# A change to a kernel

A Trainium2 kernel in raw Bass. Each change is traced through the code before it is run; then its result is given, and at the end why.

## The inputs

From the reference program:

~~~python
kernel_name = 'mk_xattn_ffn_d1_seqx_r4_c5d6ed'
~~~

The reference program's inputs, by name, type and shape:

~~~text
x: float32 [4, 512, 256]
ctx_1024: float32 [4, 512, 256]
L0_xattn_wq: float32 [256, 256]
L0_xattn_bq: float32 [256]
L0_xattn_wk: float32 [256, 256]
L0_xattn_bk: float32 [256]
L0_xattn_wv: float32 [256, 256]
L0_xattn_bv: float32 [256]
L0_xattn_wo: float32 [256, 256]
L0_xattn_bo: float32 [256]
L0_ffn_positions: int32 [256]
L0_ffn_theta: float32 [32]
L0_ffn_gamma1: float32 [256]
L0_ffn_gamma2: float32 [256]
L0_ffn_q_w: float32 [256, 1024]
L0_ffn_q_b: float32 [1024]
L0_ffn_k_w: float32 [256, 1024]
L0_ffn_k_b: float32 [1024]
L0_ffn_v_w: float32 [256, 1024]
L0_ffn_v_b: float32 [1024]
L0_ffn_o_w: float32 [1024, 256]
L0_ffn_o_b: float32 [256]
L0_ffn_router_w: float32 [256, 31]
L0_ffn_router_b: float32 [31]
L0_ffn_sh_w1: float32 [256, 256]
L0_ffn_sh_b1: float32 [256]
L0_ffn_sh_w2: float32 [256, 256]
L0_ffn_sh_b2: float32 [256]
L0_ffn_re_w1: float32 [31, 256, 256]
L0_ffn_re_b1: float32 [31, 256]
L0_ffn_re_w2: float32 [31, 256, 256]
L0_ffn_re_b2: float32 [31, 256]
~~~

## The kernel

This version passes the check below. Parts that the changes do not touch are left out, as marked.

~~~python
from contextlib import ExitStack
import numpy as np
import concourse.bass as bass
from concourse import mybir
from concourse.alu_op_type import AluOpType as ALU
F32 = mybir.dt.float32
F32R = mybir.dt.float32r
BF16 = mybir.dt.bfloat16
F16 = mybir.dt.float16
I32 = mybir.dt.int32
U32 = mybir.dt.uint32
ACT = mybir.ActivationFunctionType
AX = mybir.AxisListType
P = 128
B, S, D = 4, 512, 256
TOK = B * S
TILES = TOK // P
SB = S // P
DC = D // P
H = 16
D1 = D // H
# ... lines 22 to 24 left out
E = 31
TOPK = 3
FF = 256
NT = (TOK * TOPK + E * (P - 1)) // P
# ... lines 29 to 54 left out
    def sem(self, name):
        self.sems.append(self.nc.alloc_semaphore(f"{self.tag}_{name}"))
        return self.sems[-1]
def interleaved(x):
    return x.rearrange("t d n -> d t n")
def project1(nc, c, t):
    a = Alloc(nc, "p1")
    with a.stack:
        x, ctx_in = (a.sb(n, [P, TILES, D]) for n in ("x", "ctx"))
        xl = a.sb("xl", [P, 2, SB, D])
        xT, cT = (a.sb(n, [P, DC, TOK]) for n in ("xT", "cT"))
        wq, wk, wv = (a.sb(n, [P, DC, D]) for n in ("wq", "wk", "wv"))
        bq, bq4, bk = (a.sb(n, [P, DC]) for n in ("bq", "bq4", "bk"))
        bv = a.sb("bv", [P, D])
# ... lines 69 to 73 left out
        tb = [a.ps(f"tb{i}") for i in range(4)]
# ... lines 75 to 88 left out
        def _(pool):
# ... lines 90 to 92 left out
            pool.affine_select(out=c.ident[:, :], in_=c.ident[:, :], compare_op=ALU.not_equal, fill=1.0, base=0,
                               pattern=[[-1, P]], channel_multiplier=1).then_inc(shaped, 1)
            for b in range(B):
                pool.memset(c.v1[:, SB * VROW * b:SB * VROW * (b + 1) + (P if b == B - 1 else 0)], 1.0).then_inc(ones_set, 1)
                if b == 0:
                    pool.wait_ge(filled, 2)
                    pool.affine_select(out=c.mask_qk[:, S - P:S], in_=c.mask_qk[:, S - P:S], compare_op=ALU.is_ge,
                                       fill=MASKED, base=0, pattern=[[-1, P]], channel_multiplier=1).then_inc(c.rows1, 1)
                    pool.iota(count[:, :], pattern=[[1, S]], base=0, channel_multiplier=0).then_inc(counted, 1)
# ... lines 102 to 109 left out
        def _(sp):
# ... lines 111 to 118 left out
            for u in range(4 * B):
# ... lines 120 to 125 left out
                if u == 8:
                    for i in range(4):
                        sp.wait_ge(c.stack_out[i], 32)
                    for pair in range(4):
                        load_pair(sp, c, t, pair)
        @block.scalar
        def _(act):
            for w, name, bias, arrived in ((wk, "k", bk, wk_in), (wv, "v", bv, wv_in), (wq, "q", bq, wq_in)):
                act.dma_start(w[:, :, :], t["L0_xattn_w" + name].rearrange("(k p) n -> p k n", p=P)).then_inc(arrived, 16)
                row = t["L0_xattn_b" + name]
                act.dma_start(bias[:, :], row.to_broadcast([P, D]) if name == "v" else row).then_inc(arrived, 16)
            def turned_ctx(b):
                for k in range(DC):
                    n = DC * b + k
                    act.wait_ge(c_turned, n + 1)
                    act.activation(cT[:, k, S * b:S * b + S], tb[n % 2][:, :], ACT.Copy).then_inc(c_copied, 1)
            def turned_x(b):
                for k in range(DC):
                    n = DC * b + k
                    act.wait_ge(x_turned, n + 1)
                    act.activation(xT[:, k, S * b:S * b + S], tb[2 + n % 2][:, :], ACT.Copy).then_inc(x_copied, 1)
# ... lines 147 to 191 left out
        def _(pe):
            def turned_ctx(b):
                pe.wait_ge(c_in[b], 16)
                for k in range(DC):
# ... lines 196 to 198 left out
                    for s in range(SB):
                        mm = pe.transpose(tb[n % 2][:, P * s:P * s + P], ctx_in[:, SB * b + s, P * k:P * k + P], c.ident[:, :])
                    mm.then_inc(c_turned, 1)
            def turned_x(b):
                pe.wait_ge(xl_ready, SB * (b + 1))
                for k in range(DC):
# ... lines 205 to 207 left out
                    for s in range(SB):
                        mm = pe.transpose(tb[2 + n % 2][:, P * s:P * s + P], xl[:, b % 2, s, P * k:P * k + P], c.ident[:, :])
# ... lines 210 to 218 left out
            def values(n):
                if n >= 2:
                    pe.wait_ge(v_full, 2 * (n - 1))
                for j in range(2):
                    tile = 2 * n + j
                    for k in range(DC):
                        mm = pe.matmul(vb[n % 2][:, D * j:D * j + D], cT[:, k, P * tile:P * tile + P], wv[:, k, :],
# ... lines 226 to 251 left out
        def _(dve):
# ... lines 253 to 303 left out
            def values(n):
# ... lines 305 to 308 left out
                for j in range(2):
                    tile = 2 * n + j
                    dve.tensor_add(c.v1[:, VROW * tile:VROW * tile + VROW].rearrange("p (h d) -> p h d", h=H)[:, :, 0:D1],
                                   vb[n % 2][:, D * j:D * j + D].rearrange("p (h d) -> p h d", d=D1),
# ... lines 313 to 340 left out
        self.sem, self.n = sem, 0
    def add(self, instruction, by=1):
# ... lines 343 to 354 left out
    dve.wait_ge(tick.sem, tick.add(dve.scalar_tensor_tensor(out=r[:, dst, :], in0=square, scalar=1.5, in1=y,
                                                            op0=ALU.add, op1=ALU.mult)))
def attention1(nc, c, t):
# ... lines 358 to 362 left out
    with a.stack:
# ... lines 364 to 387 left out
        def ge(eng, sem, n):
            if n > 0:
                eng.wait_ge(sem, n)
        @block.sync
        def _(sp):
            def load_stacks(n):
                for pair in range(max(FIRST, 2 * n), 2 * n + 2):
                    r = 2 * pair % 8
                    sp.wait_ge(st_done, 3 * (2 * pair - 7) + 3)
                    load_pair(sp, c, t, pair)
                    sp.dma_start(qm[KR:KR + 1, r:r + 2, :].bitcast(F32), zero).then_inc(c.loaded[pair % 4], 16)
# ... lines 399 to 411 left out
            def load_small():
                sp.dma_start(c.bv[:, :], t["L0_ffn_v_b"]).then_inc(c.bv_in, 16)
                sp.dma_start(c.wo[:, :, :], t["L0_xattn_wo"].rearrange("(k p) n -> p k n", p=P)).then_inc(c.small_in, 16)
                sp.dma_start(c.bo[:, :], t["L0_xattn_bo"].to_broadcast([P, D])).then_inc(c.small_in, 16)
                sp.dma_start(c.g1[:, :], t["L0_ffn_gamma1"].to_broadcast([P, D])).then_inc(c.small_in, 16)
# ... lines 417 to 431 left out
            for n in range(2, QUADS):
# ... lines 433 to 439 left out
                if n > SB:
                    least, some = TOK * TOPK // P + 3 * (n - SB - 1), 3
                    if least < NT:
                        rest = t["ye"].rearrange("(p n) d -> p n d", n=NT)[:, least:least + some, :]
                        sp.dma_start(rest, c.mask_qk[:, 0:D].rearrange("p (o d) -> p o d", o=1).to_broadcast([P, some, D]))\
# ... lines 445 to 457 left out
        def _(pool):
            def select(cols):
                pool.nop(nofuse=True)
                return pool.affine_select(out=cols, in_=cols, compare_op=ALU.is_ge, fill=0.0, base=0,
# ... lines 462 to 680 left out
        def ge(eng, sem, n):
            if n > 0:
                eng.wait_ge(sem, n)
# ... lines 684 to 872 left out
def project2(nc, c, t):
    a = Alloc(nc, "p2")
    with a.stack:
# ... lines 876 to 1009 left out
        def _(pe):
            def outputs(b):
                for i in range(SB):
                    n = SB * b + i
                    bank = op[i // 2]
                    for m in range(DC):
# ... lines 1016 to 1018 left out
                        mm = pe.matmul(bank[:, D * (i % 2):D * (i % 2) + D], oT[:, b % 2, m, P * i:P * i + P],
# ... lines 1020 to 1160 left out
def mix(nc, c, t):
    a = Alloc(nc, "mx")
    with a.stack:
        CH = W2 // P
        oT, ow = c.o2, c.ow
        ob, g2, sb2 = (a.sb(n, [P, D]) for n in ("ob", "g2", "sb2"))
        rb, sb1 = a.sb("rb", [P, E]), a.sb("sb1", [P, FF // P])
        rw = a.sb("rw", [P, DC, E])
        sw1, sw2 = a.sb("sw1", [P, DC, FF]), a.sb("sw2", [P, FF // P, D])
        ao, an = a.sb("ao", [P, 2, SB, D]), a.sb("an", [P, 2, SB, D])
# ... lines 1171 to 1175 left out
        idxf, top_d = a.sb("idxf", [P, TILES, TOPK]), a.sb("top_d", [P, TILES, TOPK])
        logit_d = a.sb("logit_d", [P, TILES, E])
        member = a.sb("member", [P, TILES, E], BF16)
        picked = ao[:, :, :, :].rearrange("p h s d -> p (h s d)")[:, 0:TOPK * TILES * E].rearrange("p (k i e) -> p k i e", k=TOPK, i=TILES)
        over, ntc, nt_all = a.sb("over", [E, TILES]), a.sb("ntc", [E, 1]), a.sb("nt_all", [E, P], BF16)
        upto, before = a.sb("upto", [E, E], BF16), a.sb("before", [E, TILES, E], BF16)
# ... lines 1182 to 1187 left out
        pos, part = a.sb("pos", [P, TOPK, TILES]), a.sb("part", [P, TOPK, TILES])
        RING = 8
        hot_row, hot_tile = a.sb("hot_row", [P, RING, P], F16), a.sb("hot_tile", [P, RING, NT], F16)
        of_tile, cmp, one_root = a.sb("of_tile", [P, 1]), a.sb("cmp", [P, E]), a.sb("one_root", [P, 1])
        rank_b, count_b, ct_b, row_b, ids_b = op[0], op[1], tp[1], tp[0], op[1]
        STEPS = TOPK * TILES
# ... lines 1194 to 1203 left out
        t_done, t_copied, l_mul, l_done, h_mul, h_done, y_mul, y_done, base_step, tick_s = (a.sem(n) for n in (
            "t_done", "t_copied", "l_mul", "l_done", "h_mul", "h_done", "y_mul", "y_done", "base_step", "tick"))
# ... lines 1206 to 1246 left out
        def _(act):
# ... lines 1248 to 1253 left out
            def load_x1(b):
                act.dma_start(c.base[:, SB * b:SB * b + SB, :], t["x1"][SB * b:SB * b + SB].rearrange("s p d -> p s d"))\
# ... lines 1256 to 1268 left out
            def post(b):
# ... lines 1270 to 1274 left out
                for m in range(FF // P):
# ... lines 1276 to 1278 left out
                    act.activation(hid[:, m, :], hp[m][:, :], ACT.Gelu, bias=sb1[:, m:m + 1]).then_inc(h_done, 1)
# ... lines 1280 to 1294 left out
        def _(pe):
# ... lines 1296 to 1305 left out
            def hidden(b):
                for k in range(DC):
                    pe.wait_ge(t_copied, DC * b + k + 1)
                    for m in range(FF // P):
                        if b and not k:
                            pe.wait_ge(h_done, 2 * (b - 1) + m + 1)
# ... lines 1312 to 1321 left out
            def shared(b):
                for j in range(2):
                    if b:
                        pe.wait_ge(y_done, 2 * (b - 1) + j + 1)
                    for i in (2 * j, 2 * j + 1):
                        for m in range(FF // P):
                            pe.wait_ge(h_done, 2 * b + m + 1)
                            mm = pe.matmul(yp[j][:, D * (i % 2):D * (i % 2) + D], hid[:, m, P * i:P * i + P], sw2[:, m, :],
# ... lines 1330 to 1342 left out
            for b in range(B):
                if b and b < B:
                    pe.wait_ge(ao_done, 2 * b)
                for m in range(CH):
# ... lines 1347 to 1352 left out
                    for i in range(SB):
                        mm = pe.matmul(op[i // 2][:, D * (i % 2):D * (i % 2) + D], oT[:, g, P * i:P * i + P],
# ... lines 1355 to 1377 left out
            for n in range(STEPS):
                pe.wait_ge(hot_done, n + 1)
                pe.matmul(ids_b[:, 0:NT], hot_row[:, n % RING, :], hot_tile[:, n % RING, :], start=(n == 0),
                          stop=(n == STEPS - 1)).then_inc(id_step, 1)
        @block.gpsimd
        def _(pool):
# ... lines 1384 to 1389 left out
            def tables():
                pool.iota(e_no[:, :], pattern=[[1, E]], base=0, channel_multiplier=0).then_inc(set_up, 1)
                pool.iota(j_no[:, :], pattern=[[P, TILES]], base=0, channel_multiplier=0).then_inc(set_up, 1)
                pool.iota(t_no[:, :], pattern=[[P, TILES]], base=0, channel_multiplier=1).then_inc(set_up, 1)
                pool.iota(row_no[:, :], pattern=[[1, P]], base=0, channel_multiplier=0).then_inc(set_up, 1)
                pool.iota(p_no[:, :], pattern=[[0, 1]], base=0, channel_multiplier=1).then_inc(set_up, 1)
# ... lines 1396 to 1398 left out
                pool.affine_select(out=upper[:, :], in_=upper[:, :], compare_op=ALU.is_gt, fill=0.0, base=0,
                                   pattern=[[1, P]], channel_multiplier=-1).then_inc(set_up, 1)
                pool.affine_select(out=upto[:, :], in_=upto[:, :], compare_op=ALU.is_ge, fill=0.0, base=0,
                                   pattern=[[1, E]], channel_multiplier=-1).then_inc(set_up, 1)
                pool.affine_select(out=before[:, :, :], in_=before[:, :, :], compare_op=ALU.is_gt, fill=0.0, base=0,
# ... lines 1404 to 1409 left out
        def _(dve):
# ... lines 1411 to 1418 left out
            def norm(b):
                cols = slice(SB * b, SB * b + SB)
                dve.wait_ge(squared, SB * (b + 1))
                dve.tensor_scalar(r2[:, 0, cols], ssum[:, cols], 1.0 / D, EPS, ALU.mult, ALU.add).then_inc(root_asked, 1)
# ... lines 1423 to 1428 left out
            def base(b):
                tiles = c.base[:, SB * b:SB * b + SB, :]
                dve.wait_ge(x1_in[b], 16)
                dve.tensor_tensor(tiles, tiles, sb2[:, :].rearrange("p (o d) -> p o d", o=1).to_broadcast([P, SB, D]), ALU.add)\
# ... lines 1433 to 1440 left out
                                  tp[0][:, 0:32 * SB].rearrange("p (i e) -> p i e", e=32)[:, :, 0:E],
                                  rb[:, :].rearrange("p (o e) -> p o e", o=1).to_broadcast([P, SB, E]), ALU.add).then_inc(l_done, 1)
            def shared(b):
                dve.wait_ge(base_step, 3 * (b + 1))
                for j in range(2):
                    tiles = flat(c.base[:, SB * b + 2 * j:SB * b + 2 * j + 2, :])
                    dve.wait_ge(y_mul, 2 * b + j + 1)
                    dve.tensor_add(tiles, tiles, yp[j][:, :]).then_inc(y_done, 1)
            def then(instruction):
                dve.wait_ge(tick_s, tick.add(instruction))
            def choose(b):
                cols = slice(SB * b, SB * b + SB)
                dve.wait_ge(l_done, b + 1)
                for i in range(SB * b, SB * b + SB):
                    k = tick.add(dve.max(top[:, i, :], c.logits[:, i, :]))
                dve.wait_ge(tick_s, k)
                for i in range(SB * b, SB * b + SB):
                    k = tick.add(dve.max_index(idx[:, i, :], top[:, i, :], c.logits[:, i, :]))
                dve.wait_ge(tick_s, k)
                then(dve.tensor_copy(idxf[:, cols, :], idx[:, cols, 0:TOPK]))
                for k in range(TOPK):
                    n = tick.add(dve.tensor_tensor(c.oh[:, k, cols, :], over_tiles(e_nof[:, :], SB), over_experts(idxf[:, cols, k], SB),
                                                   ALU.is_equal))
                dve.wait_ge(tick_s, n)
                then(dve.tensor_add(member[:, cols, :], c.oh[:, 0, cols, :], c.oh[:, 1, cols, :]))
                dve.tensor_add(member[:, cols, :], member[:, cols, :], c.oh[:, 2, cols, :]).then_inc(member_done, 1)
                dve.tensor_tensor(top_d[:, cols, :], top[:, cols, 0:TOPK], top[:, cols, 0:1].to_broadcast([P, SB, TOPK]), ALU.subtract)
                dve.tensor_tensor(logit_d[:, cols, :], c.logits[:, cols, :], top[:, cols, 0:1].to_broadcast([P, SB, E]), ALU.subtract)\
                   .then_inc(spread_in, 1)
            dve.wait_ge(set_up, SETS)
            for dst, source in ((e_nof, e_no), (j_nof, j_no), (t_nof, t_no), (row_noh, row_no), (p_nof, p_no)):
                dve.tensor_copy(dst[:, :], source[:, :]).then_inc(numbers, 1)
            dve.wait_ge(numbers, 5)
            for b in range(B):
                if b:
                    base(b - 1)
                    logits(b - 1)
                outputs(b)
                norm(b)
                if b:
                    shared(b - 1)
                    choose(b - 1)
            base(B - 1)
            logits(B - 1)
            choose(B - 1)
            dve.wait_ge(counted, 1)
            then(dve.tensor_tensor(over[:, :], count_b[0:E, 0:1].to_broadcast([E, TILES]), j_nof[0:E, :], ALU.is_gt))
            then(dve.tensor_reduce(ntc[:, :], over[:, :], AX.X, ALU.add))
            dve.tensor_copy(nt_all[:, :], ntc[:, :].to_broadcast([E, P])).then_inc(nt_ready, 1)
            dve.wait_ge(totals, 1)
            then(dve.tensor_scalar(cmp[:, :], ct_b[:, 0:E], p_nof[:, 0:1], None, ALU.is_le))
            then(dve.tensor_reduce(of_tile[:, :], cmp[:, :], AX.X, ALU.add))
            dve.tensor_scalar(of_tile[:, :], of_tile[:, :], float(E - 1), None, ALU.min).then_inc(tile_of, 1)
            dve.tensor_copy(c.experts[:, P - 1:P], ct_b[0:1, E - 1:E]).then_inc(slots_known, 1)
            dve.wait_ge(placed, 1)
            dve.wait_ge(base_step, 3 * B)
            ranks = rank_b[:, 0:TILES * E].rearrange("p (i e) -> p i e", e=E)
            for k in range(TOPK):
                n = tick.add(dve.tensor_tensor(picked[:, k, :, :], c.oh[:, k, :, :], ranks, ALU.mult))
            dve.wait_ge(tick_s, n)
            then(dve.tensor_reduce(pos[:, :, :], picked[:, :, :, :], AX.X, ALU.add))
            then(dve.tensor_scalar(part[:, :, :], pos[:, :, :], 1.0 / P, (P - 1) / (2.0 * P), ALU.mult, ALU.subtract))
            then(dve.tensor_scalar(c.tile_no[:, :, :], part[:, :, :], ROUNDER, ROUNDER, ALU.add, ALU.subtract))
            then(dve.scalar_tensor_tensor(out=c.row[:, :, :], in0=c.tile_no[:, :, :], scalar=-float(P), in1=pos[:, :, :],
                                          op0=ALU.mult, op1=ALU.add))
            for n in range(STEPS):
                k, i = n // TILES, n % TILES
                if n >= RING:
                    dve.wait_ge(id_step, n - RING + 1)
                dve.tensor_scalar(hot_row[:, n % RING, :], row_noh[:, :], c.row[:, k, i:i + 1], None, ALU.is_equal)
                dve.tensor_scalar(hot_tile[:, n % RING, :], row_noh[:, 0:NT], c.tile_no[:, k, i:i + 1], t_nof[:, i:i + 1],
                                  ALU.is_equal, ALU.mult).then_inc(hot_done, 1)
            dve.wait_ge(rowed, 1)
            dve.tensor_copy(c.experts[:, 0:NT], row_b[0:1, 0:NT]).then_inc(slots_known, 1)
            dve.wait_ge(id_step, STEPS)
            dve.tensor_copy(c.ids[:, :], ids_b[:, 0:NT]).then_inc(slots_known, 1)
            dve.wait_ge(slots_known, 3)
def experts(nc, c, t, out):
    a = Alloc(nc, "ex")
    with a.stack:
# ... lines 1521 to 1527 stand in the diff
        w1 = a.sb("w1", [P, 2, DC * FF + MC])
        xT, hid = a.sb("xT", [P, 2, DC, P]), a.sb("hid", [P, 2, MC, P])
        ysb = a.sb("ysb", [P, YR, D])
        gate, gateT = c.logits, c.ow[0:E, :, :].rearrange("p k n -> p (k n)")
        b2 = a.sb("b2", [E, D])
        tot, inv, slotf = a.sb("tot", [P, TILES]), a.sb("inv", [P, TILES]), a.sb("slotf", [P, TOPK, TILES])
        tb, hb, yb, bb = ([a.ps(f"{n}{i}") for i in range(2)] for n in ("tb", "hb", "yb", "bb"))
        gathered = [a.sem(f"gathered{i}") for i in range(XR)]
        stored = [a.sem(f"stored{i}") for i in range(YR)]
# ... lines 1537 to 1547 stand in the diff
        def tile(n):
            return 0 <= n < NT
        @block.gpsimd
        def _(pool):
            for n in range(NT):
                ge(pool, turned, n - XR + 1)
                pool.indirect_dma_start(out=xg[:, n % XR, :], out_offset=None, in_=t["an"],
                                        in_offset=bass.IndirectOffsetOnAxis(ap=c.ids[:, n:n + 1], axis=0)).then_inc(gathered[n % XR], 16)
            tiles = pool.value_load(c.experts[0:1, P - 1:P], min_val=TOK * TOPK // P, max_val=NT)
            pool.wait_ge(ye_done, tiles)
            pool.wait_ge(gate_ready, 1)
            pool.nop(nofuse=True)
            for i in range(TILES):
                if i == FREE:
                    pool.wait_ge(turned, NT)
                ge(pool, summed, ADDS * (i - RING + 1))
                for k in range(TOPK):
                    pool.indirect_dma_start(out=y[:, i % RING, k, :], out_offset=None, in_=t["ye"],
                                            in_offset=bass.IndirectOffsetOnAxis(ap=c.slots[:, k, i:i + 1], axis=0))\
                        .then_inc(fetched[i % RING], 16)
        @block.sync
        def _(sp):
            sp.dma_start(b2[:, :], t["L0_ffn_re_b2"]).then_inc(b2_in, 16)
            sp.wait_ge(c.ye_set, 16 * 10)
            for n in range(NT + 2):
                if tile(n):
                    sp.wait_ge(y_copied, n + 1)
                    sp.dma_start(ye[n], ysb[:, n % YR, :]).then_inc(stored[n % YR], 16)
                if n >= 2:
                    sp.wait_ge(stored[(n - 2) % YR], 16 * ((n - 2) // YR + 1))
                    sp.nop(nofuse=True).then_inc(ye_done, 1)
            for i in range(TILES):
                sp.wait_ge(summed, ADDS * (i + 1))
                sp.dma_start(out[i // SB, P * (i % SB):P * (i % SB) + P, :], c.base[:, i, :]).then_inc(out_s, 16)
            sp.wait_ge(out_s, 16 * TILES)
        @block.tensor
        def _(pe):
            for r in range(NT + 2):
                if tile(r):
                    pe.wait_ge(gathered[r % XR], 16 * (r // XR + 1))
                    ge(pe, x_copied, r - 1)
                    for k in range(DC):
                        mm = pe.transpose(tb[r % 2][:, P * k:P * k + P], xg[:, r % XR, P * k:P * k + P], c.ident[:, :])
                    mm.then_inc(turned, 1)
                n = r - 1
                if tile(n):
                    pe.wait_ge(x_copied, n + 1)
                    pe.wait_ge(w_copied, n + 1)
                    ge(pe, h_done, n - 1)
                    for m in range(MC):
                        for k in range(DC):
                            mm = pe.matmul(hb[n % 2][:, P * m:P * m + P], w1[:, n % 2, FF * k + P * m:FF * k + P * m + P],
                                           xT[:, n % 2, k, :], start=(k == 0), stop=(k == DC - 1))
                    mm.then_inc(h_mul, 1)
                n = r - 2
                if tile(n):
                    if n == 0:
                        pe.wait_ge(c.w2_in, 16 * MC * B)
                    e = pe.value_load(c.experts[0:1, n:n + 1], min_val=0, max_val=E - 1)
                    pe.wait_ge(h_done, n + 1)
                    ge(pe, y_copied, n - 1)
                    for m in range(MC):
                        mm = pe.matmul(yb[n % 2][:, 0:D], hid[:, n % 2, m, :], c.w2[:, bass.ds(e, 1), m, :],
                                       start=(m == 0), stop=(m == MC - 1))
                    mm.then_inc(y_mul, 1)
            pe.wait_ge(gate_ready, 1)
            pe.wait_ge(x_copied, NT)
            for b in range(B):
                ge(pe, g_copied, b - 1)
                for i in range(SB):
# ... lines 1618 to 1627 stand in the diff
                n = r - 1
                if tile(n):
                    act.wait_ge(h_mul, n + 1)
                    ge(act, y_mul, n - 1)
                    for m in range(MC):
                        mm = act.activation(hid[:, n % 2, m, :], hb[n % 2][:, P * m:P * m + P], ACT.Gelu,
                                            bias=w1[:, n % 2, DC * FF + m:DC * FF + m + 1])
                    mm.then_inc(h_done, 1)
                n = r - 2
                if tile(n):
                    act.wait_ge(y_mul, n + 1)
                    ge(act, stored[n % YR], 16 * (n // YR))
                    act.activation(ysb[:, n % YR, :], yb[n % 2][:, 0:D], ACT.Copy).then_inc(y_copied, 1)
            for b in range(B):
                act.wait_ge(g_turned, b + 1)
                act.activation(gateT[:, S * b:S * b + S], tb[b % 2][0:E, :], ACT.Copy).then_inc(g_copied, 1)
        @block.vector
        def _(dve):
            def gate_part(r):
                if r < TOPK:
                    dve.tensor_tensor(picked[:, r, :, :], c.oh[:, r, :, :], c.gates[:, :, r:r + 1].to_broadcast([P, TILES, E]), ALU.mult)\
                       .then_inc(picked_k, 1)
                elif r == TOPK:
                    dve.wait_ge(picked_k, TOPK)
                    dve.tensor_add(gate[:, :, :], picked[:, 0, :, :], picked[:, 1, :, :]).then_inc(picked_k, 1)
                elif r == TOPK + 1:
                    dve.wait_ge(picked_k, TOPK + 1)
                    dve.tensor_add(gate[:, :, :], gate[:, :, :], picked[:, 2, :, :]).then_inc(gate_ready, 1)
            def close_mix(r):
                dve.wait_ge(closing, r)
                if r < 2:
                    half = c.base[:, TILES - SB + 2 * r:TILES - SB + 2 * r + 2, :].rearrange("p i d -> p (i d)")
                    dve.tensor_add(half, half, c.last[r]).then_inc(closing, 1)
                elif r == 2:
                    dve.tensor_reduce(tot[:, :], c.ex[:, :, :], AX.X, ALU.add).then_inc(closing, 1)
                elif r == 3:
                    dve.reciprocal(inv[:, :], tot[:, :]).then_inc(closing, 1)
                elif r == 4:
                    dve.tensor_tensor(c.gates[:, :, 0:TOPK], c.top_ex[:, :, :],
                                      inv[:, :].rearrange("p (i o) -> p i o", o=1).to_broadcast([P, TILES, TOPK]), ALU.mult)\
                       .then_inc(closing, 1)
                elif r == 5:
                    dve.scalar_tensor_tensor(out=slotf[:, :, :], in0=c.row[:, :, :], scalar=float(NT), in1=c.tile_no[:, :, :],
                                             op0=ALU.mult, op1=ALU.add).then_inc(closing, 1)
                elif r == 6:
                    dve.tensor_copy(c.slots[:, :, :], slotf[:, :, :]).then_inc(closing, 1)
            dve.wait_ge(c.w1_in, 16 * c.w1_loads)
            for r in range(NT):
                e = dve.value_load(c.experts[0:1, r:r + 1], min_val=0, max_val=E - 1)
                ge(dve, h_done, r - 1)
                dve.tensor_copy(w1[:, r % 2, :], c.w1[:, bass.ds(e, 1), :].rearrange("p o n -> p (o n)")).then_inc(w_copied, 1)
                dve.wait_ge(turned, r + 1)
                dve.tensor_copy(xT[:, r % 2, :, :].rearrange("p k n -> p (k n)"), tb[r % 2][:, 0:DC * P]).then_inc(x_copied, 1)
                if 1 <= r <= 7:
                    close_mix(r - 1)
                if r == 8:
                    dve.wait_ge(closing, 7)
# ... lines 1685 to 1698 stand in the diff
         "L0_ffn_o_b", "L0_ffn_router_w", "L0_ffn_router_b", "L0_ffn_sh_w1", "L0_ffn_sh_b1", "L0_ffn_sh_w2",
         "L0_ffn_sh_b2", "L0_ffn_re_w1", "L0_ffn_re_b1", "L0_ffn_re_w2", "L0_ffn_re_b2"]
def program(nc, t, out):
    def scratch(name, shape, dt=F32):
        t[name] = nc.dram_tensor(name, shape, dt).ap()
    scratch("qs1", (B * H, 2, D1, S))
    scratch("ks1", (B * H, D1, 2, S))
    scratch("o1", (QUADS, 4, 32, S))
    scratch("qs2", (QUADS, 2, 2, P, S))
    scratch("ks2", (QUADS, 2, 2, P, S))
    scratch("vs2", (QUADS, S, 4 * D2))
    scratch("r2", (B * H // 8, 8 * SB, P))
    scratch("an", (TOK, D))
    scratch("ye", (P * NT, D))
    scratch("s1", (QUADS, 4, S))
    scratch("r1", (QUADS, 4, S))
    scratch("x1", (TILES, P, D))
    scratch("xn", (TILES, P, D))
    c = Alloc(nc, "keep")
    c.keep = c
    with c.stack:
        c.w1_loads = DC * B + 1
        c.w1_in, c.w2_in, c.wqkv_in = c.sem("w1_in"), c.sem("w2_in"), c.sem("wqkv_in")
        c.small_in, c.o_scaled, c.ow_in = (c.sem(n) for n in ("small_in", "o_scaled", "ow_in"))
        c.ye_set = c.sem("ye_set")
        c.stack_out = [c.sem(f"stack_out{i}") for i in range(4)]
        c.u_out = [c.sem(f"u_out{i}") for i in range(4)]
        c.v2_out, c.resid_out = ([c.sem(f"{n}{i}") for i in range(2)] for n in ("v2_out", "resid_out"))
        c.ident = c.sb("ident", [P, P])
        c.ident_r = c.sb("ident_r", [P, P], F32R)
        c.mask_qk = c.sb("mask_qk", [P, S])
        rope = Alloc(nc, "rope")
        with rope.stack:
            c.cos, c.sin, c.cos_q, c.sin_q = (rope.sb(n, [P, S]) for n in ("cos", "sin", "cos_q", "sin_q"))
            c.oT = rope.sb("oT", [P, 2, DC, S])
            c.rot = rope.sb("rot", [P, 4, 2, S])
            c.vout = rope.sb("vout", [P, W2 + TILES * VROW + P])
            c.v1, c.x1 = c.vout[:, W2:], c.vout[:, 0:2 * W2].rearrange("p (b s d) -> p b s d", b=2, s=SB)
            c.qm1, c.km1 = rope.sb("qm1", [P, 8, S], F32R), rope.sb("km1", [P, 8, S], F32R)
            c.rows1, c.loaded = rope.sem("rows1"), [rope.sem(f"loaded{i}") for i in range(4)]
            project1(nc, c, t)
            c.wqkv = rope.sb("wqkv", [P, 3, DC, W2])
            c.wh, c.wl = (rope.sb(n, [P, 2, DC, W2], F32R) for n in ("wh", "wl"))
            c.xn, c.mv = rope.sb("xn", [P, 2, SB, D]), rope.sb("mv", [P, TILES, 2])
            c.bvp, c.ones = rope.sb("bvp", [33, W2], F32R), rope.sb("ones", [33, P], F32R)
            c.w_split, c.bv_in, c.bias_set, c.projected, c.xb_done, c.x1_done, c.xn_done = (rope.sem(n) for n in (
                "w_split", "bv_in", "bias_set", "projected", "xb_done", "x1_done", "xn_done"))
            c.rT = rope.sb("rT", [P, 2, DC, S])
            c.x, c.wo = rope.sb("x", [P, 2, SB, D]), rope.sb("wo", [P, DC, D])
            c.bo, c.g1 = rope.sb("bo", [P, D]), rope.sb("g1", [P, D])
            c.bqk, c.bv = rope.sb("bqk", [P, 2, W2 // P]), rope.sb("bv", [1, W2])
            attention1(nc, c, t)
            project2(nc, c, t)
        c.ow = c.sb("ow", [P, W2 // P, D])
        o2_w2 = c.sb("o2_w2", [P, B * H // 2 * S])
        c.o2 = o2_w2[:, :].rearrange("p (g n) -> p g n", n=S)
        c.w2 = o2_w2[:, 0:E * FF // P * D].rearrange("p (e m n) -> p e m n", e=E, m=FF // P)
        attention2(nc, c, t)
        c.w1 = c.sb("w1", [P, E, DC * FF + FF // P])
        c.base = c.sb("base", [P, TILES, D])
        c.logits, c.top_ex = c.sb("logits", [P, TILES, E]), c.sb("top_ex", [P, TILES, TOPK])
        c.ex = c.logits
        c.last = (o2_w2[:, E * FF // P * D:], c.mask_qk[:, :])
        c.gates = c.sb("gates", [P, TILES, 8])
        c.row, c.tile_no = c.sb("row", [P, TOPK, TILES]), c.sb("tile_no", [P, TOPK, TILES])
        c.slots = c.sb("slots", [P, TOPK, TILES], I32)
        c.ids = c.sb("ids", [P, NT], I32)
        c.experts = c.sb("experts", [1, P], I32)
        c.oh = c.sb("oh", [P, TOPK, TILES, E])
        mix(nc, c, t)
        experts(nc, c, t, out)
def kernel(**inputs):
    import concourse.bacc as bacc
    from concourse.bass_utils import run_bass_kernel_spmd
    x = {n: np.asarray(inputs[n]) for n in NAMES}
    for n in ("L0_xattn_bq", "L0_xattn_bk"):
        x[n] = x[n].reshape(DC, P).T
    for n in ("L0_ffn_q_w", "L0_ffn_k_w", "L0_ffn_q_b", "L0_ffn_k_b"):
        w = x[n].reshape(-1, 4, 4, D2 // 2, 2)
        x[n] = np.moveaxis(w, 4, 2).reshape(x[n].shape)
# ... lines 1779 to 1789 left out
    out = nc.dram_tensor("out", (B, S, D), F32, kind="ExternalOutput").ap()
# ... lines 1791 to 1793 left out
~~~

## The check

Each version is built for the chip and then run in the instruction-level simulator with its race detector on. The run must end, and the outputs must be finite and agree with the reference within bounds. A version can fail by a data race, a semaphore race, a deadlock, NaN or inf, wrong values, a read of memory that it has not written, or a refusal by the build. The simulator fills memory that was never written with NaN and refuses most reads of bytes that still belong to an earlier tile.

## Change 1, to the kernel above

~~~diff
--- before.py
+++ after.py
@@ -1521,7 +1521,7 @@
         MC = FF // P
         XR, YR, RING = 12, 4, 10
         FREE = RING - XR // TOPK
-        ADDS = TOPK + 1
+        ADDS = TOPK
         y = a.sb("y", [P, RING, TOPK, D])
         xg = y[:, FREE:RING, :, :].rearrange("p i k d -> p (i k) d")
         picked = y[:, 0:2, :, :].rearrange("p i k d -> p (i k d)")[:, 0:TOPK * TILES * E].rearrange("p (k i e) -> p k i e", k=TOPK, i=TILES)
@@ -1537,11 +1537,13 @@
         fetched = [a.sem(f"fetched{i}") for i in range(RING)]
         turned, x_copied, w_copied, h_mul, h_done, y_mul, y_copied, ye_done = (a.sem(n) for n in (
             "turned", "x_copied", "w_copied", "h_mul", "h_done", "y_mul", "y_copied", "ye_done"))
-        closing = a.sem("closing")
+        closing, biased = a.sem("closing"), a.sem("biased")
         summed, out_s, b2_in, picked_k, gate_ready, g_turned, g_copied, b_mul = (a.sem(n) for n in (
             "summed", "out", "b2_in", "picked", "gate_ready", "g_turned", "g_copied", "b_mul"))
         block = a.stack.enter_context(nc.Block())
         ye = t["ye"].rearrange("(p n) d -> n p d", n=NT)
+        def bias_place(i):
+            return (bb + hb + yb + tb)[i // 2][:, D * (i % 2):D * (i % 2) + D]
         def ge(eng, sem, n):
             if n > 0:
                 eng.wait_ge(sem, n)
@@ -1618,10 +1620,11 @@
                     mm = pe.transpose(tb[b % 2][0:E, P * i:P * i + P], gate[:, SB * b + i, :], c.ident[:, :])
                 mm.then_inc(g_turned, 1)
             pe.wait_ge(b2_in, 16)
+            pe.wait_ge(h_done, NT)
+            pe.wait_ge(y_copied, NT)
             for i in range(TILES):
-                pe.wait_ge(g_copied, i // SB + 1)
-                ge(pe, summed, ADDS * (i - 1))
-                pe.matmul(bb[i % 2][:, 0:D], gateT[:, P * i:P * i + P], b2[:, :], start=True, stop=True).then_inc(b_mul, 1)
+                pe.wait_ge(g_copied, B if i // 2 >= 6 else i // SB + 1)
+                pe.matmul(bias_place(i), gateT[:, P * i:P * i + P], b2[:, :], start=True, stop=True).then_inc(b_mul, 1)
         @block.scalar
         def _(act):
             for r in range(1, NT + 2):
@@ -1685,14 +1688,16 @@
                 if r >= 8:
                     gate_part(r - 8)
             for i in range(TILES):
+                if i % 2 == 0:
+                    dve.wait_ge(b_mul, i + 2)
+                    pair = c.base[:, i:i + 2, :].rearrange("p i d -> p (i d)")
+                    dve.tensor_add(pair, pair, (bb + hb + yb + tb)[i // 2][:, :]).then_inc(biased, 1)
+                    dve.wait_ge(biased, i // 2 + 1)
                 dve.wait_ge(fetched[i % RING], 16 * TOPK * (i // RING + 1))
                 for k in range(TOPK):
                     ge(dve, summed, ADDS * i + k)
                     dve.scalar_tensor_tensor(out=c.base[:, i, :], in0=y[:, i % RING, k, :], scalar=c.gates[:, i, k:k + 1],
                                              in1=c.base[:, i, :], op0=ALU.mult, op1=ALU.add).then_inc(summed, 1)
-                dve.wait_ge(b_mul, i + 1)
-                dve.wait_ge(summed, ADDS * i + TOPK)
-                dve.tensor_add(c.base[:, i, :], c.base[:, i, :], bb[i % 2][:, 0:D]).then_inc(summed, 1)
 NAMES = ["x", "ctx_1024", "L0_xattn_wq", "L0_xattn_bq", "L0_xattn_wk", "L0_xattn_bk", "L0_xattn_wv",
          "L0_xattn_bv", "L0_xattn_wo", "L0_xattn_bo", "L0_ffn_theta", "L0_ffn_gamma1", "L0_ffn_gamma2",
          "L0_ffn_q_w", "L0_ffn_q_b", "L0_ffn_k_w", "L0_ffn_k_b", "L0_ffn_v_w", "L0_ffn_v_b", "L0_ffn_o_w",
~~~

### Trace

1. The diff, hunk by hunk.
- `ADDS = TOPK`: 3 instead of 4. It scales the `summed` waits on pool, sync and vector.
- A new semaphore `biased`, and `bias_place(i)`, which maps tile i to list entry i//2 of `bb + hb + yb + tb`, columns 256*(i%2) to +256.
- Tensor engine: two new waits (`h_done` NT, `y_copied` NT). The `summed` wait is removed, the `g_copied` wait is altered, and the matmul output moves to `bias_place(i)`.
- Vector engine: at every even i there is a `b_mul` wait, a two-tile add from a whole bank into `c.base`, and a `biased` wait. The per-tile add at the end, with its `b_mul` and `summed` waits, is removed.

2. `ADDS` and the number of increments. Each tile now makes TOPK = 3 increments of `summed`, all from `scalar_tensor_tensor`. Tile 0 brings it to 3, tile 7 to 24, tile 15 to 48.
The vector wait `ge(dve, summed, ADDS * i + k)` asks for 0 (no wait), 1, 2 in tile 0; 21, 22, 23 in tile 7; 45, 46, 47 in tile 15. Each value equals the increments issued before that instruction, so every addition waits for its predecessor.
Sync waits `ADDS * (i + 1)`: 3 for tile 0, 24 for tile 7, 48 for tile 15. The last is reached exactly.
Pool waits `ADDS * (i - RING + 1)`: at i = 10 it needs 3, so tile 0 has finished with slot 0; at i = 15 it needs 18, so tile 5 has finished with slot 5. The tensor engine no longer uses `summed`. The counts agree.

3. Can `bias_place` index wrongly, or overrun a bank? `tb, hb, yb, bb` each come from a list comprehension of two, so the sum is a list of eight. i = 0, 1 give bb[0]; i = 4, 5 give hb[0]; i = 10, 11 give yb[1]; i = 12, 13 give tb[0]; i = 15 gives tb[1] columns 256 to 511.
The body of `ps` is left out. In this block `tb[b % 2][0:E, P * i:P * i + P]` reaches column 511, and in `mix` `dve.tensor_add(tiles, tiles, yp[j][:, :])` pairs a whole `ps` tensor with two 256-column tiles. Both fit 512 fp32 columns, one 2 KiB bank. Index and shape close.

4. Two matmuls with `start=True` now share a bank. Does the second damage the first? The Trainium skill's PSUM page says the first flag clears the written bits over the bank but leaves the data, and that trouble comes when another group is still to accumulate. Tile 0's group is one matmul with start and stop, finished before tile 1's starts. Its columns 0 to 255 keep their values; columns 256 to 511 are overwritten. No later matmul adds to the first half. Stale data in a recycled bank is likewise overwritten, and all 512 columns are covered by the pair.

5. Reuse of hb (i = 4 to 7). Its readers are the Gelu activations on scalar, with `mm.then_inc(h_done, 1)` once per n on the last m. NT = (6144 + 31*127)//128 = 10081//128 = 78. `pe.wait_ge(h_done, NT)` needs the last Gelu of n = 77; the m = 0 activation stands ahead of it on the scalar engine's strict FIFO queue, the same completion protocol as `ge(pe, h_done, n - 1)`. No hb reader remains.

6. Reuse of yb (i = 8 to 11). The reader is `act.activation(ysb..., yb[n % 2][:, 0:D], ACT.Copy).then_inc(y_copied, 1)`, once for each of 78 values of n. `pe.wait_ge(y_copied, NT)` waits for all of them. Columns 256 to 511 of yb have no other user. Closed.

7. Reuse of tb (i = 12 to 15). Vector reads of tb end with `x_copied`, and `pe.wait_ge(x_copied, NT)` precedes the gate transposes. Scalar then reads tb[0] for b = 0, 2 and tb[1] for b = 1, 3. At i = 12 the wait is `g_copied` 4, after the last read of both banks. Without the conditional, 12//4 + 1 is also 4, so the conditional alters nothing. Could an earlier bias matmul touch tb while scalar copies b = 1 to 3? i = 0 to 11 write only bb, hb and yb, so no bank is shared.

8. Does gateT exist when read? Tile i reads columns 128i to 128i+127. i = 0 to 3 need b = 0's copy and wait for 1; i = 7 waits for 2; i = 11 waits for 3. `b2_in` 16 is still awaited. Closed.

9. With the `summed` wait removed, can tensor overwrite a bank that vector still reads? Formerly bb alternated. Now each bank gets exactly one pair, and no later write follows in this block, the last one. The read of bank i//2 is behind `dve.wait_ge(b_mul, i + 2)`: 2 at i = 0, 8 at i = 6, 16 at i = 14, each meaning both matmuls of that pair completed. Tensor may meanwhile write the next bank, never the one being read. The collision question closes on `b_mul`, which only tensor increments.

10. Can the new waits close a cycle? Tensor's waits need the scalar and vector r loops plus the stores that free ysb. Scalar needs `stored`, from sync, which needs only `y_copied`. Vector's r loop precedes its first `b_mul` wait, and `gate_ready` comes from r = 12, well before r = 77. The gate transposes are issued before the new waits, and scalar copies them after its r loop. Pool waits for `ye_done`, `gate_ready`, `turned` and `summed`, none of which requires a bias matmul ahead of the first fetches; its i = 10 fetch needs `summed` 3, which needs fetches of tile 0 and b_mul 2. Sync's output waits come after all ye stores. No cycle.

11. Ordering on `c.base`. The pair add writes tiles i and i+1, increments `biased`, and `dve.wait_ge(biased, i // 2 + 1)` asks for 1 at i = 0, 4 at i = 6, 8 at i = 14. Both tiles' weighted additions follow it, so the same-engine read-after-write is fenced. For i + 1 no second add occurs, and the wait already covers it.
Does the last part of `base` have its closing add? `close_mix` writes tiles 12 to 15 at r = 1, 2, and `dve.wait_ge(closing, 7)` at r = 8 covers them. Could the store of tile i meet a pair add? The store waits 3(i+1), while the pair add covering tile i precedes all three of its additions, and the next pair touches i+2 and i+3 or higher. Closed.

12. Legality and values. The add takes one SBUF input and one PSUM input and writes SBUF, all fp32; the PSUM page allows one tensor input from PSUM. Both sides are [128, 512], and `c.base[:, i:i + 2, :]` is contiguous for the merge. The matmul output is 256 fp32 columns inside one bank, contraction over 31 partitions from partition 0. The sum is base + bias + three weighted rows, merely reordered, so only rounding moves. One more semaphore replaces nothing, but the named ones in this block number roughly fifty; the full total depends on left-out lines.

13. Weighing: no fault was found. The riskiest new access is the bias matmul into tb[0] and tb[1], recently read by scalar, closed by `pe.wait_ge(g_copied, B if i // 2 >= 6 else i // SB + 1)`; next comes hb and yb, closed by the waits for NT. The forecast is that the version passes.

Verdict before the run: it passes the check (chance of passing: 94 in 100).

### Result

The version passed the check.

## Why change 1 passed

A near version failed with a data race:

~~~text
PsumBankConflict: PSUM bank conflict (core 0): DVE READ(ex_bb0) and the earlier PE WRITE(ex_bb0) both use PSUM bank 6, partitions 0-31, and nothing orders them: the earlier instruction is PE instruction #4207 and engine DVE is only synchronized with PE instructions through #4206.
Prior Instruction I-16543 :  PE Matmult wait:S[ex_g_copied]>=1 out=[dt.float32@ex_bb0_set+256:[[512, 128], [1, 256]]] in=[dt.float32@ex_b2_set:[[256, 31], [1, 256]], dt.float32@keep_ow_set+128:[[2048, 31], [1, 128]]] start_tensor_calc=True stop_tensor_calc=True tile_size=(32, 128) tile_position=(0, 0)  update:S[ex_b_mul]++1
[cut]
~~~

From that version to this one:

~~~diff
--- before.py
+++ after.py
@@ -1522,5 +1522,5 @@
         XR, YR, RING = 12, 4, 10
         FREE = RING - XR // TOPK
-        ADDS = TOPK + 1
+        ADDS = TOPK
         y = a.sb("y", [P, RING, TOPK, D])
         xg = y[:, FREE:RING, :, :].rearrange("p i k d -> p (i k) d")
@@ -1538,5 +1538,5 @@
         turned, x_copied, w_copied, h_mul, h_done, y_mul, y_copied, ye_done = (a.sem(n) for n in (
             "turned", "x_copied", "w_copied", "h_mul", "h_done", "y_mul", "y_copied", "ye_done"))
-        closing = a.sem("closing")
+        closing, biased = a.sem("closing"), a.sem("biased")
         summed, out_s, b2_in, picked_k, gate_ready, g_turned, g_copied, b_mul = (a.sem(n) for n in (
             "summed", "out", "b2_in", "picked", "gate_ready", "g_turned", "g_copied", "b_mul"))
@@ -1689,9 +1689,12 @@
                     gate_part(r - 8)
             for i in range(TILES):
-                dve.wait_ge(b_mul, i + 1)
-                dve.tensor_add(c.base[:, i, :], c.base[:, i, :], bias_place(i)).then_inc(summed, 1)
+                if i % 2 == 0:
+                    dve.wait_ge(b_mul, i + 2)
+                    pair = c.base[:, i:i + 2, :].rearrange("p i d -> p (i d)")
+                    dve.tensor_add(pair, pair, (bb + hb + yb + tb)[i // 2][:, :]).then_inc(biased, 1)
+                    dve.wait_ge(biased, i // 2 + 1)
                 dve.wait_ge(fetched[i % RING], 16 * TOPK * (i // RING + 1))
                 for k in range(TOPK):
-                    dve.wait_ge(summed, ADDS * i + k + 1)
+                    ge(dve, summed, ADDS * i + k)
                     dve.scalar_tensor_tensor(out=c.base[:, i, :], in0=y[:, i % RING, k, :], scalar=c.gates[:, i, k:k + 1],
                                              in1=c.base[:, i, :], op0=ALU.mult, op1=ALU.add).then_inc(summed, 1)
~~~

Adjacent tiles now share a PSUM bank: `bias_place(i)` puts tile 0 in columns 0 to 255 of bb[0] and tile 1 in columns 256 to 511. The only wait between the two matmuls is the `g_copied` wait, which tile 0 has already met, so the tensor engine does not wait for vector and a reader could meet the second write. The near version did: `dve.wait_ge(b_mul, i + 1)` asks for 1 at i = 0, and vector then reads the first half. The message shows that read of ex_bb0 against the matmul writing `ex_bb0_set+256`, PE instruction #4207, with DVE synchronized only through #4206. Disjoint columns do not help. The message names the bank and partitions 0-31, and the Trainium skill's PSUM page states the rule as bank × quadrant, not address.

Here `dve.wait_ge(b_mul, i + 2)` under `if i % 2 == 0` asks for 2, 4, up to 16. Both writers of the bank have then completed, and one add reads the whole bank. Later matmuls write other banks, and no bank gets a second pair. The earlier hb and yb readers are closed by `pe.wait_ge(h_done, NT)` and `pe.wait_ge(y_copied, NT)`, the tb readers by the `g_copied` wait of 4. On the SBUF side, `dve.wait_ge(biased, i // 2 + 1)` orders the pair add before the weighted additions, and `ADDS = TOPK` matches three increments per tile. The simulator pass settles nothing about the chip.

The trace in hindsight. The forecast was right, and step 9 decided it: the pair wait holds vector off until both writers of the bank are done. Step 10 is false in "from sync, which needs only `y_copied`": sync first waits `c.ye_set` for 160 and also waits on `stored`. The pass shows that no cycle arises. Step 11 is false for odd i in "the next pair touches i+2 and i+3 or higher": after an odd tile i the next pair is i+1 and i+2. It still does not touch tile i, so the step's conclusion holds. Step 12 says the block's named semaphores "number roughly fifty"; they are 12 + 4 + 10 + 8 + 2 + 8 = 44. Step 3 rested on the unprinted body of `ps`; the message's row step of 512 and offset 256 confirm two tiles per bank. The semaphore total in step 12 also rested on left-out lines, and the passing build settles it.

To carry over. When a change packs two matmul outputs into one PSUM bank and the tensor engine does not wait for the reader between them, check that the first reader waits for the last matmul into that bank and quadrant, not merely for the one that wrote its own columns.
